# A change to a kernel

A Trainium2 kernel in Tile for eight cores. Each change is traced through the code before it is run; then its result is given, and at the end why.

## The inputs

From the reference program:

~~~python
kernel_name = 'mk_macaron_d1_jaxref_r8_382a0a'
~~~

The reference program's inputs, by name, type and shape, before any split over the cores:

~~~text
L0_attn_x: bfloat16 [1, 1024, 256]
L0_attn_Wq: bfloat16 [256, 256]
L0_attn_Wk: bfloat16 [256, 64]
L0_attn_Wv: bfloat16 [256, 64]
L0_attn_Wo: bfloat16 [256, 256]
L0_attn_bo: bfloat16 [256]
L0_ffn_router_weight: bfloat16 [8, 256]
L0_ffn_e_score_correction_bias: bfloat16 [8]
L0_ffn_gate_w: bfloat16 [8, 176, 256]
L0_ffn_up_w: bfloat16 [8, 176, 256]
L0_ffn_down_w: bfloat16 [8, 256, 176]
L0_ffn_shared_gate_w: bfloat16 [352, 256]
L0_ffn_shared_up_w: bfloat16 [352, 256]
L0_ffn_shared_down_w: bfloat16 [256, 352]
~~~

## The kernel

This version passes the check below.

~~~python
import concourse.bass as bass
from concourse import mybir
BF = mybir.dt.bfloat16
F32 = mybir.dt.float32
ACT = mybir.ActivationFunctionType
ALU = mybir.AluOpType
AX = mybir.AxisListType
G8 = [list(range(8))]
NEG = -1.0e30
CORES = ("core_a", "core_b", "hbm")
def input_shard_spec():
    return {
        "L0_attn_x": (None, CORES, None),
        "L0_ffn_gate_w": (CORES, None, None),
        "L0_ffn_up_w": (CORES, None, None),
        "L0_ffn_down_w": (CORES, None, None),
    }
def kernel(tc, ins, outs):
    nc = tc.nc
    out = outs[0][:]
    ins = {k: v[:] for k, v in ins.items()}
    gate_w, up_w, down_w = ins["L0_ffn_gate_w"], ins["L0_ffn_up_w"], ins["L0_ffn_down_w"]
    sgw, suw, sdw = ins["L0_ffn_shared_gate_w"], ins["L0_ffn_shared_up_w"], ins["L0_ffn_shared_down_w"]
    EN = mybir.EngineType
    with (
        tc.sbuf_pool(name="const", bufs=1) as cp,
        tc.sbuf_pool(name="work", bufs=2) as wp,
        tc.psum_pool(name="psR", bufs=4) as psR,
        tc.psum_pool(name="psT", bufs=2) as psT,
        tc.psum_pool(name="psY", bufs=2) as psY,
        tc.manual_schedule(),
    ):
        gn = cp.tile([128, 256], BF, name="gn")
        un = cp.tile([128, 256], BF, name="un")
        ln_ = cp.tile([96, 256], BF, name="lnat")
        dn = cp.tile([128, 2, 176], BF, name="dn")
        x = cp.tile([128, 256], BF, name="x")
        rwn = cp.tile([8, 256], BF, name="rwn")
        biasb = cp.tile([128, 8], BF, name="biasb")
        sgn = cp.tile([128, 2, 256], BF, name="sgn")
        sun = cp.tile([128, 2, 256], BF, name="sun")
        sgl = cp.tile([128, 256], BF, name="sgl")
        sul = cp.tile([128, 256], BF, name="sul")
        sdn = cp.tile([128, 2, 384], BF, name="sdn")
        wq = cp.tile([128, 2, 256], BF, name="wq")
        wk = cp.tile([128, 2, 64], BF, name="wk")
        wv = cp.tile([128, 2, 64], BF, name="wv")
        wo = cp.tile([128, 2, 256], BF, name="wo")
        bo = cp.tile([128, 256], BF, name="bo")
        nc.scalar.dma_start(out=x[:], in_=ins["L0_attn_x"][0])
        nc.sync.dma_start(out=gn[:], in_=gate_w[0, 0:128, :])
        nc.scalar.dma_start(out=un[:], in_=up_w[0, 0:128, :])
        nc.sync.dma_start(out=rwn[:], in_=ins["L0_ffn_router_weight"])
        nc.scalar.preload_act_table_set("natural_log_exp_and_others")
        nc.sync.dma_start(out=dn[:], in_=down_w[0].rearrange("(p j) i -> p j i", j=2))
        nc.sync.dma_start(out=biasb[:], in_=ins["L0_ffn_e_score_correction_bias"].partition_broadcast(128))
        nc.sync.dma_start(out=sgn[:], in_=sgw[0:256, :].rearrange("(p j) h -> p j h", j=2))
        nc.sync.dma_start(out=sgl[0:96, :], in_=sgw[256:352, :])
        nc.sync.dma_start(out=ln_[0:48, :], in_=gate_w[0, 128:176, :])
        nc.sync.dma_start(out=ln_[48:96, :], in_=up_w[0, 128:176, :])
        nc.sync.dma_start(out=sun[:], in_=suw[0:256, :].rearrange("(p j) h -> p j h", j=2))
        nc.sync.dma_start(out=sul[0:96, :], in_=suw[256:352, :])
        nc.sync.dma_start(out=sdn[:, :, 0:352], in_=sdw.rearrange("(p j) i -> p j i", j=2))
        def attention_loads():
            for t in (wq, wk, wv, wo, bo):
                nc.gpsimd.memset(t[0:1, 0:1] if len(t.shape) == 2 else t[0:1, 0, 0:1], 0.0)
            nc.sync.dma_start(out=wq[:], in_=ins["L0_attn_Wq"].rearrange("(k p) m -> p k m", p=128))
            nc.sync.dma_start(out=wk[:], in_=ins["L0_attn_Wk"].rearrange("(k p) m -> p k m", p=128))
            nc.sync.dma_start(out=wv[:], in_=ins["L0_attn_Wv"].rearrange("(k p) m -> p k m", p=128))
            nc.sync.dma_start(out=wo[:], in_=ins["L0_attn_Wo"].rearrange("(k p) m -> p k m", p=128))
            nc.sync.dma_start(out=bo[:], in_=ins["L0_attn_bo"].partition_broadcast(128))
        ident = cp.tile([128, 128], BF, name="ident")
        ownG = cp.tile([128, 2, 128], BF, name="ownG")
        ownU = cp.tile([128, 2, 128], BF, name="ownU")
        ownL = cp.tile([128, 16, 2, 2, 3], BF, name="ownL")
        ownD = cp.tile([128, 256], BF, name="ownD")
        ownE = cp.tile([16, 3, 256], BF, name="ownE")
        aG = cp.tile([128, 8, 2, 128], BF, name="aG")
        aU = cp.tile([128, 8, 2, 128], BF, name="aU")
        aL = cp.tile([128, 8, 16, 2, 2, 3], BF, name="aL")
        aD = cp.tile([128, 8, 256], BF, name="aD")
        aE = cp.tile([128, 3, 256], BF, name="aE")
        eps = cp.tile([128, 1], F32, name="eps")
        c256 = cp.tile([128, 128], BF, name="c256")
        ntri = cp.tile([128, 8, 8], F32, name="ntri")
        def ptile(y=False):
            return (psY if y else psT).tile([128, 8, 128], BF, name="pt", tag="y" if y else "pt")
        wqp = cp.tile([128, 2, 4, 4, 32], BF, name="wqp")
        wkv = cp.tile([128, 2, 4, 32], BF, name="wkv")
        va = cp.tile([128, 2, 4, 17], BF, name="va")
        mkq = cp.tile([128, 2, 128], BF, name="mkq")
        core0 = cp.tile([128, 8], F32, name="core0")
        negid = cp.tile([128, 128], BF, name="negid")
        ones = cp.tile([128, 1], BF, name="ones")
        x1 = cp.tile([128, 256], F32, name="x1")
        x1b = cp.tile([128, 256], F32, name="x1b")
        weights = tc.collective(replica_groups=G8, shared_outs=[aG[:], aU[:], aL[:], aD[:], aE[:]], sems=5)
        cc1 = weights.__enter__()
        nc.vector.memset(ident[:], 1.0)
        nc.gpsimd.affine_select(out=ident[:], in_=ident[:], compare_op=ALU.is_equal, fill=0.0, base=0, pattern=[[-1, 128]], channel_multiplier=1)
        nc.vector.memset(eps[:], 1e-5)
        nc.vector.memset(c256[:], 1.0 / 256)
        nc.vector.memset(ntri[:], -1e-36)
        nc.vector.memset(sgl[96:128, :], 0.0)
        nc.vector.memset(sul[96:128, :], 0.0)
        nc.vector.memset(sdn[:, :, 352:384], 0.0)
        nc.gpsimd.affine_select(out=ntri[:], in_=ntri[:], compare_op=ALU.is_gt, fill=0.0, base=0, pattern=[[1, 8], [-1, 8]], channel_multiplier=0)
        nc.vector.memset(mkq[:], 1.0)
        nc.vector.memset(core0[:], 0.0)
        nc.vector.memset(core0[:, 0:1], 1.0)
        nc.vector.memset(ones[:], 1.0)
        nc.vector.memset(va[:], 1.0)
        nc.gpsimd.affine_select(out=mkq[:, 0, :], in_=mkq[:, 0, :], compare_op=ALU.is_gt, fill=0.0, base=0, pattern=[[-1, 128]], channel_multiplier=1)
        nc.gpsimd.affine_select(out=mkq[:, 1, :], in_=mkq[:, 1, :], compare_op=ALU.is_ge, fill=0.0, base=0, pattern=[[1, 128]], channel_multiplier=-1)
        pid = nc.vector.partition_id()
        slot = (pid + 7) % 8
        def warm(n, cols=512, pool=None):
            warm_ps = (pool or psT).tile([128, cols], F32, name="warm", tag="r" if pool is psR else "pt")
            for _ in range(n):
                nc.tensor.matmul(warm_ps[:], lhsT=ident[:], rhs=ident[:].unsqueeze(1).to_broadcast([128, cols // 128, 128]), start=True, stop=True)
        def own_in(nat, own):
            pt = ptile()
            for k in range(2):
                nc.tensor.transpose(pt[:, k, :], nat[:, 128 * k : 128 * k + 128], ident[:])
            nc.vector.tensor_copy(own[:], pt[:, 0:2, :])
        def raw_transposed():
            px = ptile(True)
            for k in range(2):
                nc.tensor.transpose(px[:, k, :], x[:, 128 * k : 128 * k + 128], ident[:])
            return px
        def own_left():
            pt = ptile()
            for k in range(2):
                nc.tensor.transpose(pt[:, k, 0:96], ln_[:, 128 * k : 128 * k + 128], ident[0:96, 0:96])
            for k in range(2):
                nc.vector.tensor_copy(ownL[:, :, k, :, :], pt[:, k, 0:96].rearrange("p (m c i) -> p i m c", m=2, c=3))
        def own_down():
            pt = ptile()
            for j in range(2):
                nc.tensor.transpose(pt[:, j, :], dn[:, j, 0:128], ident[:])
            return lambda: nc.scalar.copy(ownD[:].rearrange("p (j f) -> p j f", j=2), pt[:, 0:2, :])
        def own_down_left():
            pt = ptile(True)
            for kk in range(3):
                for j in range(2):
                    nc.tensor.transpose(pt[0:16, 2 * kk + j, :], dn[:, j, 128 + 16 * kk : 144 + 16 * kk], ident[:])
            nc.scalar.copy(ownE[:].rearrange("p k (j f) -> p (k j) f", j=2), pt[0:16, 0:6, :])
        def send_weights(names):
            s = cc1.sems
            sends = {
                "G": (aG, aG[:], ownG[:], "R p k f -> S p R k f"),
                "U": (aU, aU[:], ownU[:], "R p k f -> S p R k f"),
                "L": (aL, aL[:].rearrange("p r i k m c -> p r (i k m c)"), ownL[:].rearrange("p i k m c -> p (i k m c)"), "R p f -> S p R f"),
                "D": (aD, aD[:], ownD[:], "R p f -> S p R f"),
                "E": (aE, aE[:], ownE[:], "R p k f -> S (R p) k f"),
            }
            for n in names:
                t, o, i, e = sends[n]
                sem = s["GULDE".index(n)]
                inc = cc1.remote_dma_broadcast_einops(o, i, remote_sem=sem, repeat=e)
                cc1.wait_inc(sem, inc, acquire=[t[:]])
            if "E" in names:
                weights.__exit__(None, None, None)
        def masks():
            nc.vector.tensor_scalar(negid[:], ident[:], NEG, None, op0=ALU.mult)
            nc.vector.tensor_scalar(mkq[:, 1, :], mkq[:, 1, :], core0[:, bass.ds(pid, 1)], None, op0=ALU.max)
        def rstd_of(src):
            st = wp.tile([128, 6], F32, name="st")
            mv = wp.tile([128, 2], F32, name="mv")
            ln = wp.tile([128, 1], F32, name="ln")
            rs = wp.tile([128, 1], F32, name="rs")
            nc.vector.bn_stats(st[:], src)
            nc.vector.bn_aggr(mv[:], st[:])
            nc.scalar.activation(ln[:], mv[:, 1:2], ACT.Ln, bias=eps[:])
            nc.scalar.activation(rs[:], ln[:], ACT.Exp, scale=-0.5)
            return mv, rs
        def transpose2(src, dst):
            n = src.shape[1] // 128
            pt = ptile()
            for k in range(n):
                nc.tensor.transpose(pt[:, k, :], src[:, 128 * k : 128 * k + 128], ident[:])
            nc.vector.tensor_copy(dst, pt[:, 0:n, :])
        nrw = cp.tile([128, 2, 8], F32, name="nrw")
        rT = cp.tile([128, 2, 8], BF, name="rT")
        bias32 = cp.tile([128, 8], F32, name="bias32")
        ident32 = cp.tile([128, 128], F32, name="ident32")
        def router_weights():
            pt = ptile()
            for k in range(2):
                nc.tensor.transpose(pt[:, k, 0:8], rwn[:, 128 * k : 128 * k + 128], ident[0:8, 0:8])
            nc.vector.tensor_copy(rT[:], pt[:, 0:2, 0:8])
            warm(4, 128, psR)
            pl = psT.tile([128, 8], F32, name="pl", tag="pt")
            for k in range(2):
                nc.tensor.matmul(pl[:], lhsT=c256[:], rhs=rT[:, k, :], start=(k == 0), stop=(k == 1))
            nc.vector.tensor_tensor(nrw[:], pl[:].unsqueeze(1).to_broadcast([128, 2, 8]), rT[:], op=ALU.subtract)
        sgT = cp.tile([128, 2, 3, 128], BF, name="sgT")
        suT = cp.tile([128, 2, 3, 128], BF, name="suT")
        sdT = cp.tile([128, 3, 256], BF, name="sdT")
        def shared_in(m):
            nat, left, T, copy = ((sgn, sgl, sgT, nc.scalar.copy), (sun, sul, suT, nc.vector.tensor_copy))[m]
            pt = ptile()
            for k in range(2):
                for j in range(2):
                    nc.tensor.transpose(pt[:, 3 * k + j, :], nat[:, j, 128 * k : 128 * k + 128], ident[:])
                nc.tensor.transpose(pt[:, 3 * k + 2, :], left[:, 128 * k : 128 * k + 128], ident[:])
            return lambda: copy(T[:].rearrange("p k c f -> p (k c) f"), pt[:, 0:6, :])
        def shared_down():
            pt = ptile(True)
            for j in range(2):
                for c in range(2):
                    nc.tensor.transpose(pt[:, 2 * c + j, :], sdn[:, j, c : 256 : 2], ident[:])
                nc.tensor.transpose(pt[:, 4 + j, :], sdn[:, j, 256:384], ident[:])
            return lambda: nc.scalar.copy(sdT[:].rearrange("p c (j f) -> p (c j) f", j=2), pt[:, 0:6, :])
        def wtile(m, k, c):
            if c < 8:
                return (aG, aU)[m][:, c, k, :]
            if c < 11:
                return aL[:, :, :, k, m, c - 8].rearrange("p r i -> p (r i)")
            return (sgT, suT)[m][:, k, c - 11, :]
        def dtile(c):
            if c < 8:
                return aD[:, c, :]
            if c < 11:
                return aE[:, c - 8, :]
            return sdT[:, c - 11, :]
        def ffn(src, dst, first, after_normalised=None):
            xT32 = wp.tile([128, 2, 128], F32, name="xT32")
            xh = wp.tile([128, 256], BF, name="xh")
            xT = wp.tile([128, 2, 128], BF, name="xT")
            ex = wp.tile([128, 8], F32, name="ex")
            def stats():
                return rstd_of(src)
            groups = ((11, 3), (0, 4), (4, 4), (8, 3)) if first else ((11, 2), (0, 4), (4, 4), (8, 3), (13, 1))
            pg, pu, hs = {}, {}, {}
            def project(m, gi):
                c0, n = groups[gi]
                p = psR.tile([128, 4, 128], F32, name="pp", tag="r")
                (pg, pu)[m][gi] = p
                for c in range(c0, c0 + n):
                    for k in range(2):
                        nc.tensor.matmul(p[:, c - c0, :], lhsT=wtile(m, k, c), rhs=xT[:, k, :], start=(k == 0), stop=(k == 1))
            sgs, us = {}, {}
            def silu(gi):
                c0, n = groups[gi]
                sgs[gi] = wp.tile([128, 4, 128], BF, name="sg%d" % gi)
                nc.scalar.activation(sgs[gi][:, 0:n, :], pg[gi][:, 0:n, :], ACT.Silu)
            def up_copy(gi):
                c0, n = groups[gi]
                us[gi] = wp.tile([128, 4, 128], BF, name="us%d" % gi)
                nc.scalar.copy(us[gi][:, 0:n, :], pu[gi][:, 0:n, :])
            def gated(gi):
                c0, n = groups[gi]
                hs[gi] = wp.tile([128, 4, 128], BF, name="h%d" % c0)
                nc.vector.tensor_tensor(hs[gi][:, 0:n, :], sgs[gi][:, 0:n, :], us.get(gi, pu[gi])[:, 0:n, :], op=ALU.mult)
            def weighted(gi):
                c0, n = groups[gi]
                w = cwb[:, c0 : c0 + n, :] if c0 < 8 else cwb[:, 8:9, :].to_broadcast([128, 3, 128])
                nc.vector.tensor_tensor(hs[gi][:, 0:n, :], hs[gi][:, 0:n, :], w, op=ALU.mult)
            def down(gi):
                c0, n = groups[gi]
                y, a, b = (ysr[0][:], 11, 13) if c0 >= 11 else (ysr[1][:], 0, 10)
                for c in range(c0, c0 + n):
                    nc.tensor.matmul(y, lhsT=hs[gi][:, c - c0, :], rhs=dtile(c), start=(c == a), stop=(c == b))
            w0 = wp.tile([128, 8], F32, name="w0")
            ws = wp.tile([128, 1], F32, name="ws")
            wr = wp.tile([128, 1], F32, name="wr")
            xs = wp.tile([128, 256], F32, name="xs")
            cwb = wp.tile([128, 9, 128], BF, name="cwb")
            def normalised():
                nc.vector.tensor_scalar(xh[:], src, mv[:, 0:1], rs[:], op0=ALU.subtract, op1=ALU.mult)
            def logits():
                pl = psT.tile([128, 8], F32, name="pl", tag="pt")
                for k in range(2):
                    nc.tensor.matmul(pl[:], lhsT=xT32[:, k, :], rhs=nrw[:, k, :], start=(k == 0), stop=(k == 1))
                nc.scalar.activation(ex[:], pl[:], ACT.Exp, scale=rs[:])
                if not first:
                    nc.scalar.preload_act_table(ACT.Silu)
            def rank(v, n):
                df = wp.tile([128, n, n], F32, name="df%d" % n)
                rk = wp.tile([128, n], F32, name="rk%d" % n)
                nc.vector.tensor_tensor(df[:], v.unsqueeze(1).to_broadcast([128, n, n]), v.unsqueeze(2).to_broadcast([128, n, n]), op=ALU.subtract)
                nc.vector.tensor_tensor(df[:], df[:], ntri[:, 0:n, 0:n], op=ALU.is_gt)
                nc.vector.tensor_reduce(rk[:], df[:], axis=AX.X, op=ALU.add)
                return rk
            r = {}
            def route_groups(between=lambda: None):
                sc = wp.tile([128, 8], F32, name="sc")
                nc.vector.tensor_scalar(ex[:], ex[:], 1.0, None, op0=ALU.add)
                nc.vector.reciprocal(sc[:], ex[:])
                sf = wp.tile([128, 8], F32, name="sf")
                nc.vector.tensor_tensor(sf[:], sc[:], bias32[:], op=ALU.add)
                gs = wp.tile([128, 4], F32, name="gs")
                nc.vector.tensor_tensor(gs[:], sf[:, 0:8:2], sf[:, 1:8:2], op=ALU.add)
                between()
                r4 = rank(gs[:], 4)
                ms = wp.tile([128, 8], F32, name="ms")
                nc.vector.scalar_tensor_tensor(ms[:].rearrange("p (g b) -> p g b", b=2), r4[:].unsqueeze(2).to_broadcast([128, 4, 2]), 2.0, sf[:].rearrange("p (g b) -> p g b", b=2), op0=ALU.is_lt, op1=ALU.mult)
                r.update(sc=sc, ms=ms)
            def route_experts():
                sc, ms = r["sc"], r["ms"]
                r8 = rank(ms[:], 8)
                wx = wp.tile([128, 8, 16], BF, name="wx")
                nc.vector.scalar_tensor_tensor(wx[:], r8[:].unsqueeze(2).to_broadcast([128, 8, 16]), 2.0, sc[:].unsqueeze(2).to_broadcast([128, 8, 16]), op0=ALU.is_lt, op1=ALU.mult)
                r.update(r8=r8, wx=wx)
            def expert_weights(parts):
                wx = r["wx"]
                for c0, n in parts:
                    pc = psT.tile([128, n, 128], F32, name="pc", tag="pt")
                    for c in range(c0, c0 + n):
                        l = wx[:, c, 0:1].to_broadcast([128, 128]) if c < 8 else wx[:].rearrange("p e i -> p (e i)")
                        nc.tensor.matmul(pc[:, c - c0, :], lhsT=l, rhs=ident[:], start=True, stop=True)
                    nc.scalar.copy(cwb[:, c0 : c0 + n, :], pc[:])
            def weight_sum(i):
                if i == 0:
                    nc.vector.scalar_tensor_tensor(w0[:], r["r8"][:], 2.0, r["sc"][:], op0=ALU.is_lt, op1=ALU.mult)
                elif i == 1:
                    nc.vector.tensor_reduce(ws[:], w0[:], axis=AX.X, op=ALU.add)
                elif i == 2:
                    nc.vector.tensor_scalar(ws[:], ws[:], 1e-20, 0.8, op0=ALU.add, op1=ALU.mult)
                else:
                    nc.vector.reciprocal(wr[:], ws[:])
            v = lambda t: t.rearrange("t (j p) -> t j p", j=2)
            def shared_sum():
                nc.vector.scalar_tensor_tensor(v(xs[:]), v(ysr[0][:]), 0.5, src.rearrange("t (p j) -> t j p", j=2), op0=ALU.mult, op1=ALU.add)
            if first:
                warm(6, 128, psR)
                own_in(gn, ownG)
                warm(2, 128, psR)
                mv, rs = stats()
                p32 = raw_transposed()
                nc.vector.tensor_copy(xT32[:], p32[:, 0:2, :])
                warm(2, 128, psR)
                router_weights()
                warm(3, 128, psR)
                own_in(un, ownU)
                normalised()
                send_weights("GU")
                warm(2, 128, psR)
                logits()
                warm(2, 128, psR)
                transpose2(xh[:], xT[:])
                nc.scalar.preload_act_table(ACT.Silu)
                copy_own_down = own_down()
                copy_own_down()
                nc.vector.tensor_copy(bias32[:], biasb[:])
                warm(2, 128, psR)
                project(0, 1)
                route_groups(own_left)
                project(0, 2)
                silu(1)
                silu(2)
                copy_gate = shared_in(0)
                copy_gate()
                copy_up = shared_in(1)
                project(1, 1)
                project(1, 2)
                own_down_left()
                send_weights("LDE")
                project(0, 0)
                silu(0)
                route_experts()
                copy_up()
                gated(1)
                expert_weights(((0, 4), (4, 4)))
                copy_down = shared_down()
                gated(2)
                masks()
                project(1, 0)
                project(0, 3)
                project(1, 3)
                copy_down()
                silu(3)
                expert_weights(((8, 1),))
                weight_sum(0)
                weighted(1)
                weight_sum(1)
                weighted(2)
                gated(0)
                weight_sum(2)
                gated(3)
                weight_sum(3)
                weighted(3)
                ysr = [None, psY.tile([128, 256], F32, name="yr", tag="y")]
                down(1)
                down(2)
                ysr[0] = psY.tile([128, 256], F32, name="ys", tag="y")
                down(0)
                shared_sum()
                down(3)
            else:
                p32 = psT.tile([128, 2, 128], F32, name="p32", tag="pt")
                for k in range(2):
                    nc.tensor.transpose(p32[:, k, :], src[:, 128 * k : 128 * k + 128], ident32[:])
                mv, rs = stats()
                nc.scalar.copy(xT32[:], p32[:])
                warm(2, 512, psR)
                normalised()
                if after_normalised is not None:
                    after_normalised()
                logits()
                transpose2(xh[:], xT[:])
                warm(1, 256, psR)
                for gi in (1, 2):
                    project(0, gi)
                    project(1, gi)
                silu(1)
                up_copy(1)
                silu(2)
                project(0, 3)
                project(1, 3)
                up_copy(2)
                silu(3)
                route_groups()
                route_experts()
                gated(1)
                gated(2)
                expert_weights(((0, 4), (4, 4)))
                project(0, 0)
                project(1, 0)
                gated(3)
                expert_weights(((8, 1),))
                project(0, 4)
                project(1, 4)
                silu(0)
                silu(4)
                weight_sum(0)
                weighted(1)
                ysr = [psY.tile([128, 256], F32, name="ysr", tag="y") for _ in range(2)]
                down(1)
                weight_sum(1)
                weighted(2)
                down(2)
                weighted(3)
                weight_sum(2)
                gated(0)
                weight_sum(3)
                gated(4)
                down(3)
                down(0)
                down(4)
                shared_sum()
            nc.vector.scalar_tensor_tensor(dst.rearrange("t (p j) -> t j p", j=2), v(ysr[1][:]), wr[:], v(xs[:]), op0=ALU.mult, op1=ALU.add)
        def attention_constants():
            nc.gpsimd.memset(wqp[:], 0.0)
            attention_loads()
            nc.gpsimd.tensor_copy(ident32[:], ident[:])
            nc.gpsimd.tensor_copy(wkv[:, :, :, 0:16], wk[:].rearrange("p k (g d) -> p k g d", g=4))
            nc.gpsimd.tensor_copy(wkv[:, :, :, 16:32], wv[:].rearrange("p k (g d) -> p k g d", g=4))
        ffn(x[:], x1[:], True)
        attention_constants()
        nc.scalar.preload_act_table_set("natural_log_exp_and_others")
        for k in range(2):
            nc.scalar.mul(wqp[:, k, :, :, 0:16], wq[:, k, :].rearrange("p (g r d) -> p r g d", g=4, r=4), 0.25)
        banks = [[]]
        def masked_bank(b, g):
            ps = psR.tile([128, 4, 128], F32, name="ps", tag="r")
            banks[b].append(ps)
            nc.tensor.matmul(ps[:].rearrange("p a f -> p (a f)"), lhsT=negid[:], rhs=mkq[:, b, :].unsqueeze(1).to_broadcast([128, 4, 128]), start=True, stop=False)
        xa = cp.tile([128, 256], BF, name="xa")
        mv, rs = rstd_of(x1[:])
        nc.vector.tensor_scalar(xa[:], x1[:], mv[:, 0:1], rs[:], op0=ALU.subtract, op1=ALU.mult)
        nc.vector.tensor_tensor(x1b[:], x1[:], bo[:], op=ALU.add)
        for g in range(4):
            masked_bank(0, g)
        warm(2)
        xaT = cp.tile([128, 2, 128], BF, name="xaT")
        transpose2(xa[:], xaT[:])
        kv = cp.tile([128, 128], BF, name="kv")
        kvo = cp.tile([128, 128], BF, name="kvo")
        every = cp.tile([128, 8, 128], BF, name="every")
        pk = psT.tile([128, 128], F32, name="pk", tag="pt")
        for k in range(2):
            nc.tensor.matmul(pk[:], lhsT=wkv[:, k, :, :].rearrange("p g d -> p (g d)"), rhs=xaT[:, k, :], start=(k == 0), stop=(k == 1))
        nc.vector.tensor_copy(kvo[:], pk[:])
        with tc.collective(replica_groups=G8, shared_outs=[every[:]], sems=1) as cc:
            (recv,) = cc.sems
            inc = cc.remote_dma_broadcast_einops(every[:], kvo[:], remote_sem=recv, repeat="R p f -> S p R f")
            cc.wait_inc(recv, inc, acquire=[every[:]])
        pq = psT.tile([128, 4, 128], F32, name="pq", tag="pt")
        qT = cp.tile([128, 4, 128], BF, name="qT")
        for r in range(4):
            for k in range(2):
                nc.tensor.matmul(pq[:, r, :], lhsT=wqp[:, k, r, :, :].rearrange("p g d -> p (g d)"), rhs=xaT[:, k, :], start=(k == 0), stop=(k == 1))
        nc.scalar.copy(qT[:], pq[:])
        warm(2)
        po = [psY.tile([128, 8, 17], F32, name="po", tag="y") for _ in range(2)]
        pT = cp.tile([128, 2, 4, 4, 128], BF, name="pT")
        def score(b, g):
            o = 32 * g
            nc.tensor.matmul(banks[b][g][:].rearrange("p a f -> p (a f)"), lhsT=(kvo, kv)[b][o : o + 32, :], rhs=qT[o : o + 32, :, :].rearrange("p r f -> p (r f)"), start=False, stop=True, tile_position=(o, 0))
        def weight(b, g):
            nc.scalar.activation(pT[:, b, g, :, :], banks[b][g][:], ACT.Exp)
        def value_rows(b):
            pt = ptile()
            nc.tensor.transpose(pt[:, 0, :], (kvo, kv)[b][:], ident[:])
            nc.vector.tensor_copy(va[:, b, :, 0:16], pt[:, 0, :].rearrange("p (g d) -> p g d", g=4)[:, :, 16:32])
        def values(b, g):
            for r in range(4):
                nc.tensor.matmul(po[g // 2][:, 4 * (g % 2) + r, :], lhsT=pT[:, b, g, r, :], rhs=va[:, b, g, :], start=(b + g % 2 + r == 0), stop=(b + g % 2 + r == 5))
        for g in range(4):
            score(0, g)
        for g in range(4):
            weight(0, g)
        value_rows(0)
        warm(2)
        nc.vector.tensor_copy(kv[:], every[:, bass.ds(slot, 1), :].rearrange("p a f -> p (a f)"))
        value_rows(1)
        banks.append([])
        for g in (0, 2):
            masked_bank(1, g)
            masked_bank(1, g + 1)
            score(1, g)
            score(1, g + 1)
            weight(1, g)
            weight(1, g + 1)
        for g in range(4):
            values(0, g)
        warm(1, 512, psR)
        rden = cp.tile([128, 16], F32, name="rden")
        at = cp.tile([128, 256], BF, name="at")
        atT = cp.tile([128, 2, 128], BF, name="atT")
        x2 = cp.tile([128, 256], F32, name="x2")
        def normalise(po, hf):
            a = slice(8 * hf, 8 * hf + 8)
            nc.vector.reciprocal(rden[:, a], po[:, :, 16])
            nc.vector.tensor_tensor(at[:, 128 * hf : 128 * hf + 128].rearrange("p (h d) -> p h d", h=8), po[:, :, 0:16], rden[:, a].unsqueeze(2).to_broadcast([128, 8, 16]), op=ALU.mult)
        def project_out(pw, hf):
            pt = ptile()
            nc.tensor.transpose(pt[:, 0, :], at[:, 128 * hf : 128 * hf + 128], ident[:])
            nc.vector.tensor_copy(atT[:, hf, :], pt[:, 0, :])
            nc.tensor.matmul(pw[:], lhsT=atT[:, hf, :], rhs=wo[:, hf, :], start=(hf == 0), stop=(hf == 1))
        rng = cp.tile([128, 16], F32, name="rng")
        far = cp.tile([128, 1], F32, name="far")
        safe = cp.tile([128, 1], BF, name="safe")
        cnt = cp.tile([1, 1], mybir.dt.int32, name="cnt")
        values(1, 0)
        values(1, 1)
        normalise(po[0], 0)
        nc.vector.tensor_tensor(rng[:, 0:8], rden[:, 0:8], po[0][:, :, 16], op=ALU.max)
        values(1, 2)
        warm(1)
        values(1, 3)
        pt = ptile()
        nc.tensor.transpose(pt[:, 0, :], at[:, 0:128], ident[:])
        normalise(po[1], 1)
        nc.vector.tensor_tensor(rng[:, 8:16], rden[:, 8:16], po[1][:, :, 16], op=ALU.max)
        nc.vector.tensor_copy(atT[:, 0, :], pt[:, 0, :])
        warm(1)
        pt2 = ptile()
        nc.tensor.transpose(pt2[:, 0, :], at[:, 128:256], ident[:])
        nc.vector.tensor_copy(atT[:, 1, :], pt2[:, 0, :])
        nc.vector.tensor_reduce(far[:], rng[:], axis=AX.X, op=ALU.max)
        nc.vector.tensor_scalar(safe[:], far[:], 1e25, None, op0=ALU.is_lt)
        pw = psY.tile([128, 256], F32, name="pw", tag="y")
        for k in range(2):
            nc.tensor.matmul(pw[:], lhsT=atT[:, k, :], rhs=wo[:, k, :], start=(k == 0), stop=(k == 1))
        pc = psT.tile([1, 1], F32, name="pc", tag="pt")
        warm(1, 512, psR)
        nc.tensor.matmul(pc[:], lhsT=safe[:], rhs=ones[:], start=True, stop=True)
        nc.vector.tensor_tensor(x2[:], pw[:], x1b[:], op=ALU.add)
        nc.scalar.copy(cnt[:], pc[:])
        warm(1, 512, psR)
        x3 = cp.tile([128, 256], BF, name="x3")
        loaded = []
        def load_count():
            loaded.append(nc.values_load(cnt[0:1, 0:1], min_val=0, max_val=128, skip_runtime_bounds_check_because="a count of 128 partitions"))
        ffn(x2[:], x3[:], False, load_count)
        with tc.If(loaded[0] != 128, preferred_fallthrough_block=False):
            pf = psY.tile([128, 16, 17], F32, name="pf", tag="y")
            for hp in range(8):
                g, r0 = hp // 2, 2 * (hp % 2)
                o = 32 * g
                ps = psR.tile([128, 2, 2, 128], F32, name="pf2", tag="r")
                for b in range(2):
                    nc.tensor.matmul(ps[:, :, b, :], lhsT=mkq[:, b, :], rhs=negid[:].unsqueeze(1).to_broadcast([128, 2, 128]), start=(b == 0), stop=False)
                for b in range(2):
                    ks = (kvo, kv)[b][o : o + 32, :]
                    for a in range(2):
                        nc.tensor.matmul(ps[:, a, b, :], lhsT=qT[o : o + 32, r0 + a, :], rhs=ks, start=False, stop=(a + b == 2), tile_position=(o, 0))
                nm = wp.tile([128, 2], F32, name="nm")
                nc.vector.tensor_reduce(nm[:], ps[:].rearrange("p a b f -> p a (b f)"), axis=AX.X, op=ALU.max)
                nc.vector.tensor_scalar(nm[:], nm[:], -1.0, None, op0=ALU.mult)
                pe = wp.tile([128, 2, 2, 128], BF, name="pe")
                for a in range(2):
                    nc.scalar.activation(pe[:, a, :, :], ps[:, a, :, :], ACT.Exp, bias=nm[:, a : a + 1])
                pt = ptile()
                for a in range(2):
                    for b in range(2):
                        nc.tensor.transpose(pt[:, 2 * a + b, :], pe[:, a, b, :], ident[:])
                pet = wp.tile([128, 4, 128], BF, name="pet")
                nc.vector.tensor_copy(pet[:], pt[:, 0:4, :])
                for a in range(2):
                    for b in range(2):
                        nc.tensor.matmul(pf[:, 4 * g + r0 + a, :], lhsT=pet[:, 2 * a + b, :], rhs=va[:, b, g, :], start=(b == 0), stop=(b == 1))
            pw = psT.tile([128, 256], F32, name="pw2", tag="pt")
            for hf in range(2):
                normalise(pf[:, 8 * hf : 8 * hf + 8, :], hf)
                project_out(pw, hf)
            nc.vector.tensor_tensor(x2[:], pw[:], x1b[:], op=ALU.add)
            ffn(x2[:], x3[:], False)
        allx = cp.tile([128, 8, 256], BF, name="allx")
        with tc.collective(replica_groups=G8, shared_outs=[allx[:]], sems=2) as cc:
            for i in range(2):
                a = slice(64 * i, 64 * i + 64)
                inc = cc.remote_dma_broadcast_einops(allx[a], x3[a, :], remote_sem=cc.sems[i], repeat="R p f -> S p R f")
                cc.wait_inc(cc.sems[i], inc, acquire=[allx[a]])
        o = out[0].rearrange("(r p) f -> p r f", p=128)
        nc.sync.dma_start(out=o[0:64], in_=allx[0:64])
        nc.scalar.dma_start(out=o[64:128], in_=allx[64:128])
~~~

## The check

Each version is built for the chip and then run in the instruction-level simulator with its race detector on. The run must end, and the outputs must be finite and agree with the reference within bounds. A version can fail by a data race, a semaphore race, a deadlock, NaN or inf, wrong values, a read of memory that it has not written, or a refusal by the build. The simulator fills memory that was never written with NaN and refuses most reads of bytes that still belong to an earlier tile. Tile gives a tile its slot at its first write; tiles of one tag take their slots in the order in which the code first writes them, while other ready work may be reordered; a deadlock over slots is found when the kernel is built.

## Change 1, to the kernel above

~~~diff
--- before.py
+++ after.py
@@ -25,7 +25,7 @@
     with (
         tc.sbuf_pool(name="const", bufs=1) as cp,
         tc.sbuf_pool(name="work", bufs=2) as wp,
-        tc.psum_pool(name="psR", bufs=4) as psR,
+        tc.psum_pool(name="psR", bufs=1) as psR,
         tc.psum_pool(name="psT", bufs=2) as psT,
         tc.psum_pool(name="psY", bufs=2) as psY,
         tc.manual_schedule(),
@@ -89,6 +89,7 @@
         wkv = cp.tile([128, 2, 4, 32], BF, name="wkv")
         va = cp.tile([128, 2, 4, 17], BF, name="va")
         mkq = cp.tile([128, 2, 128], BF, name="mkq")
+        mk3 = cp.tile([128, 2, 64], BF, name="mk3")
         core0 = cp.tile([128, 8], F32, name="core0")
         negid = cp.tile([128, 128], BF, name="negid")
         ones = cp.tile([128, 1], BF, name="ones")
@@ -114,10 +115,15 @@
         nc.gpsimd.affine_select(out=mkq[:, 1, :], in_=mkq[:, 1, :], compare_op=ALU.is_ge, fill=0.0, base=0, pattern=[[1, 128]], channel_multiplier=-1)
         pid = nc.vector.partition_id()
         slot = (pid + 7) % 8
+        R = psR.tile([128, 4, 512], F32, name="R")
+        turns = [0]
+        def rbank():
+            turns[0] += 1
+            return R[:, (turns[0] - 1) % 4, :]
         def warm(n, cols=512, pool=None):
-            warm_ps = (pool or psT).tile([128, cols], F32, name="warm", tag="r" if pool is psR else "pt")
+            warm_ps = rbank()[:, 0:cols] if pool is psR else psT.tile([128, cols], F32, name="warm", tag="pt")[:]
             for _ in range(n):
-                nc.tensor.matmul(warm_ps[:], lhsT=ident[:], rhs=ident[:].unsqueeze(1).to_broadcast([128, cols // 128, 128]), start=True, stop=True)
+                nc.tensor.matmul(warm_ps, lhsT=ident[:], rhs=ident[:].unsqueeze(1).to_broadcast([128, cols // 128, 128]), start=True, stop=True)
         def own_in(nat, own):
             pt = ptile()
             for k in range(2):
@@ -235,7 +241,7 @@
             pg, pu, hs = {}, {}, {}
             def project(m, gi):
                 c0, n = groups[gi]
-                p = psR.tile([128, 4, 128], F32, name="pp", tag="r")
+                p = rbank().rearrange("p (c f) -> p c f", c=4)
                 (pg, pu)[m][gi] = p
                 for c in range(c0, c0 + n):
                     for k in range(2):
@@ -439,12 +445,19 @@
                 down(3)
                 down(0)
                 down(4)
-                shared_sum()
-            nc.vector.scalar_tensor_tensor(dst.rearrange("t (p j) -> t j p", j=2), v(ysr[1][:]), wr[:], v(xs[:]), op0=ALU.mult, op1=ALU.add)
+            src_v, dst_v = src.rearrange("t (p j) -> t j p", j=2), dst.rearrange("t (p j) -> t j p", j=2)
+            if first:
+                nc.vector.scalar_tensor_tensor(dst_v, v(ysr[1][:]), wr[:], v(xs[:]), op0=ALU.mult, op1=ALU.add)
+            else:
+                nc.vector.scalar_tensor_tensor(v(xs[:]), v(ysr[1][:]), wr[:], src_v, op0=ALU.mult, op1=ALU.add)
+                nc.vector.scalar_tensor_tensor(dst_v, v(ysr[0][:]), 0.5, v(xs[:]), op0=ALU.mult, op1=ALU.add)
         def attention_constants():
             nc.gpsimd.memset(wqp[:], 0.0)
             attention_loads()
             nc.gpsimd.tensor_copy(ident32[:], ident[:])
+            nc.gpsimd.tensor_copy(mk3[:, 1, :], mkq[:, 1, 0:64])
+            nc.gpsimd.tensor_copy(mk3[0:64, 0, :], mkq[0:64, 0, 0:64])
+            nc.gpsimd.tensor_copy(mk3[64:128, 0, :], mkq[64:128, 1, 64:128])
             nc.gpsimd.tensor_copy(wkv[:, :, :, 0:16], wk[:].rearrange("p k (g d) -> p k g d", g=4))
             nc.gpsimd.tensor_copy(wkv[:, :, :, 16:32], wv[:].rearrange("p k (g d) -> p k g d", g=4))
         ffn(x[:], x1[:], True)
@@ -452,17 +465,17 @@
         nc.scalar.preload_act_table_set("natural_log_exp_and_others")
         for k in range(2):
             nc.scalar.mul(wqp[:, k, :, :, 0:16], wq[:, k, :].rearrange("p (g r d) -> p r g d", g=4, r=4), 0.25)
-        banks = [[]]
-        def masked_bank(b, g):
-            ps = psR.tile([128, 4, 128], F32, name="ps", tag="r")
-            banks[b].append(ps)
-            nc.tensor.matmul(ps[:].rearrange("p a f -> p (a f)"), lhsT=negid[:], rhs=mkq[:, b, :].unsqueeze(1).to_broadcast([128, 4, 128]), start=True, stop=False)
+        XS = R[:].rearrange("p g (t r f) -> p g t r f", t=2, r=4)
+        flat = lambda t: t.rearrange("p a f -> p (a f)")
+        lo, hi = slice(0, 64), slice(64, 128)
+        def masked_group(g):
+            nc.tensor.matmul(XS[:, g], lhsT=negid[:], rhs=mk3[:].unsqueeze(2).to_broadcast([128, 2, 4, 64]), start=True, stop=False)
         xa = cp.tile([128, 256], BF, name="xa")
         mv, rs = rstd_of(x1[:])
         nc.vector.tensor_scalar(xa[:], x1[:], mv[:, 0:1], rs[:], op0=ALU.subtract, op1=ALU.mult)
         nc.vector.tensor_tensor(x1b[:], x1[:], bo[:], op=ALU.add)
         for g in range(4):
-            masked_bank(0, g)
+            masked_group(g)
         warm(2)
         xaT = cp.tile([128, 2, 128], BF, name="xaT")
         transpose2(xa[:], xaT[:])
@@ -477,46 +490,58 @@
             (recv,) = cc.sems
             inc = cc.remote_dma_broadcast_einops(every[:], kvo[:], remote_sem=recv, repeat="R p f -> S p R f")
             cc.wait_inc(recv, inc, acquire=[every[:]])
-        pq = psT.tile([128, 4, 128], F32, name="pq", tag="pt")
+        pq = (psY.tile([128, 4, 64], F32, name="pq", tag="y"), psT.tile([128, 4, 64], F32, name="pq", tag="pt"))
         qT = cp.tile([128, 4, 128], BF, name="qT")
-        for r in range(4):
-            for k in range(2):
-                nc.tensor.matmul(pq[:, r, :], lhsT=wqp[:, k, r, :, :].rearrange("p g d -> p (g d)"), rhs=xaT[:, k, :], start=(k == 0), stop=(k == 1))
-        nc.scalar.copy(qT[:], pq[:])
-        warm(2)
-        po = [psY.tile([128, 8, 17], F32, name="po", tag="y") for _ in range(2)]
-        pT = cp.tile([128, 2, 4, 4, 128], BF, name="pT")
-        def score(b, g):
-            o = 32 * g
-            nc.tensor.matmul(banks[b][g][:].rearrange("p a f -> p (a f)"), lhsT=(kvo, kv)[b][o : o + 32, :], rhs=qT[o : o + 32, :, :].rearrange("p r f -> p (r f)"), start=False, stop=True, tile_position=(o, 0))
-        def weight(b, g):
-            nc.scalar.activation(pT[:, b, g, :, :], banks[b][g][:], ACT.Exp)
+        for h in (1, 0):
+            for r in range(4):
+                for k in range(2):
+                    nc.tensor.matmul(pq[h][:, r, :], lhsT=wqp[:, k, r, :, :].rearrange("p g d -> p (g d)"), rhs=xaT[:, k, (lo, hi)[h]], start=(k == 0), stop=(k == 1))
+        nc.scalar.copy(qT[:, :, hi], pq[1][:])
+        nc.vector.tensor_copy(qT[:, :, lo], pq[0][:])
+        pO = cp.tile([128, 4, 4, 64], BF, name="pO")
+        pP = cp.tile([128, 4, 2, 4, 64], BF, name="pP")
+        own = [p.tile([128, 2, 4, 64], F32, name="own", tag=t) for p, t in ((psT, "pt"), (psY, "y"))]
+        for half in range(2):
+            nc.tensor.matmul(own[half][:].rearrange("p b a f -> p (b a) f"), lhsT=negid[:], rhs=mkq[:, 0, hi].unsqueeze(1).to_broadcast([128, 8, 64]), start=True, stop=False)
+        def score(out_, keys, qs, g, col, last):
+            o = slice(32 * g, 32 * g + 32)
+            nc.tensor.matmul(flat(out_), lhsT=keys[o], rhs=qT[o, :, qs], start=False, stop=last, tile_position=(32 * g, col))
         def value_rows(b):
-            pt = ptile()
+            pt = ptile(b == 0)
             nc.tensor.transpose(pt[:, 0, :], (kvo, kv)[b][:], ident[:])
             nc.vector.tensor_copy(va[:, b, :, 0:16], pt[:, 0, :].rearrange("p (g d) -> p g d", g=4)[:, :, 16:32])
-        def values(b, g):
+        def values_own(g):
             for r in range(4):
-                nc.tensor.matmul(po[g // 2][:, 4 * (g % 2) + r, :], lhsT=pT[:, b, g, r, :], rhs=va[:, b, g, :], start=(b + g % 2 + r == 0), stop=(b + g % 2 + r == 5))
+                h = 4 * (g % 2) + r
+                nc.tensor.matmul(po[g // 2][hi, h, :], lhsT=pO[:, g, r, :], rhs=va[:, 0, g, :], start=(h == 0), stop=False, tile_position=(0, 64))
+        def values(g):
+            for r in range(4):
+                h = 4 * (g % 2) + r
+                nc.tensor.matmul(po[g // 2][lo, h, :], lhsT=pP[lo, g, 0, r, :], rhs=va[lo, 0, g, :], start=(h == 0), stop=False, tile_position=(0, 0))
+                nc.tensor.matmul(po[g // 2][hi, h, :], lhsT=pP[hi, g, 0, r, :], rhs=va[hi, 1, g, :], start=False, stop=(h == 7), tile_position=(64, 64))
+            for r in range(4):
+                h = 4 * (g % 2) + r
+                nc.tensor.matmul(po[g // 2][lo, h, :], lhsT=pP[:, g, 1, r, :], rhs=va[:, 1, g, :], start=False, stop=(h == 7), tile_position=(0, 0))
+        for g in (0, 2):
+            score(own[g // 2][:, 0], kvo, hi, g, 0, False)
         for g in range(4):
-            score(0, g)
+            score(XS[lo, g, 0], kvo[:, lo], lo, g, 0, False)
+        for g in (1, 3):
+            score(own[g // 2][:, 1], kvo, hi, g, 0, True)
+        for half in range(2):
+            nc.scalar.activation(pO[:, 2 * half : 2 * half + 2], own[half][:], ACT.Exp)
+        value_rows(0)
+        warm(1)
+        nc.vector.tensor_copy(kv[:], every[:, bass.ds(slot, 1), :].rearrange("p a f -> p (a f)"))
         for g in range(4):
-            weight(0, g)
-        value_rows(0)
-        warm(2)
-        nc.vector.tensor_copy(kv[:], every[:, bass.ds(slot, 1), :].rearrange("p a f -> p (a f)"))
-        value_rows(1)
-        banks.append([])
-        for g in (0, 2):
-            masked_bank(1, g)
-            masked_bank(1, g + 1)
-            score(1, g)
-            score(1, g + 1)
-            weight(1, g)
-            weight(1, g + 1)
+            score(XS[hi, g, 0], kv[:, hi], hi, g, 64, False)
+            score(XS[:, g, 1], kv, lo, g, 0, True)
+            nc.scalar.activation(pP[:, g].rearrange("p t r f -> p (t r f)"), R[:, g], ACT.Exp)
+            if g == 1:
+                value_rows(1)
+        po = [psY.tile([128, 8, 17], F32, name="po", tag="y") for _ in range(2)]
         for g in range(4):
-            values(0, g)
-        warm(1, 512, psR)
+            values_own(g)
         rden = cp.tile([128, 16], F32, name="rden")
         at = cp.tile([128, 256], BF, name="at")
         atT = cp.tile([128, 2, 128], BF, name="atT")
@@ -534,13 +559,13 @@
         far = cp.tile([128, 1], F32, name="far")
         safe = cp.tile([128, 1], BF, name="safe")
         cnt = cp.tile([1, 1], mybir.dt.int32, name="cnt")
-        values(1, 0)
-        values(1, 1)
+        values(0)
+        values(1)
         normalise(po[0], 0)
         nc.vector.tensor_tensor(rng[:, 0:8], rden[:, 0:8], po[0][:, :, 16], op=ALU.max)
-        values(1, 2)
+        values(2)
         warm(1)
-        values(1, 3)
+        values(3)
         pt = ptile()
         nc.tensor.transpose(pt[:, 0, :], at[:, 0:128], ident[:])
         normalise(po[1], 1)
@@ -571,7 +596,7 @@
             for hp in range(8):
                 g, r0 = hp // 2, 2 * (hp % 2)
                 o = 32 * g
-                ps = psR.tile([128, 2, 2, 128], F32, name="pf2", tag="r")
+                ps = rbank().rearrange("p (a b f) -> p a b f", a=2, b=2)
                 for b in range(2):
                     nc.tensor.matmul(ps[:, :, b, :], lhsT=mkq[:, b, :], rhs=negid[:].unsqueeze(1).to_broadcast([128, 2, 128]), start=(b == 0), stop=False)
                 for b in range(2):
@@ -579,7 +604,7 @@
                     for a in range(2):
                         nc.tensor.matmul(ps[:, a, b, :], lhsT=qT[o : o + 32, r0 + a, :], rhs=ks, start=False, stop=(a + b == 2), tile_position=(o, 0))
                 nm = wp.tile([128, 2], F32, name="nm")
-                nc.vector.tensor_reduce(nm[:], ps[:].rearrange("p a b f -> p a (b f)"), axis=AX.X, op=ALU.max)
+                nc.vector.tensor_reduce(nm[:], ps.rearrange("p a b f -> p a (b f)"), axis=AX.X, op=ALU.max)
                 nc.vector.tensor_scalar(nm[:], nm[:], -1.0, None, op0=ALU.mult)
                 pe = wp.tile([128, 2, 2, 128], BF, name="pe")
                 for a in range(2):
~~~

### Trace

1. The diff in order.
 - psR goes to bufs=1, with one tile `R` [128,4,512] F32 (4 banks). `rbank()` hands out banks by turn to `warm`, `project` and the fallback.
 - `mk3` is a new bf16 mask [128,2,64], filled by GpSimd copies.
 - The second ffn drops `shared_sum` for two fused adds at its end.
 - `masked_group` and `XS` put the four score groups in `R`'s banks.
 - pq is split into query halves (tags y, pt). `own` is two tiles (pt, y). `pO` and `pP` replace `pT`.
 - `score`, `values_own` and `values` are rewritten with tile positions, and `po` is allocated later.
 - The fallback reads `rbank()`.

2. PSUM space. `R` holds 4 x 512 x 4 = 8192 bytes per partition, 4 banks. psT and psY take 2 each, so 8 of 8. `own` is 2 x 4 x 64 x 4 = 2048 bytes, one bank. It fits.

3. Could a rotated bank be overwritten before a read that stands later in the text? One tile has no slot release, so only program order protects it. First ffn: eight `warm` calls take turns 0-7. project(0,1) is turn 8 (bank 0), (0,2) bank 1, then silu(1) and silu(2) read both. (1,1) is bank 2, (1,2) bank 3, (0,0) bank 0 after silu(1). gated(1) and gated(2) read banks 2 and 3. Then (1,0) takes bank 1, (0,3) bank 2, (1,3) bank 3. The later reads, silu(3), gated(0) and gated(3), precede `masked_group`. Every overwrite follows its reads.

4. The same for the second ffn. Turns 16 and 17 are the late psR `warm` calls, 18 and 19 the ffn's own. (0,1),(1,1),(0,2),(1,2) take banks 0-3. silu(1), up_copy(1) and silu(2) precede (0,3) in bank 0 and (1,3) in bank 1. up_copy(2) reads bank 3 and silu(3) bank 0. (0,0) goes to bank 2, (1,0) to bank 3. gated(3) reads bank 1 before (1,4) takes it, and (0,4) takes bank 0 after silu(3). gated(0) reads bank 3 and gated(4) bank 1, with no later write between. In the fallback each `ps` is consumed in its own trip. This closes by textual order.

5. Final sums. First `xs = ysr[1]*wr + src_v`, then `dst_v = ysr[0]*0.5 + xs`. That is the same sum as before, and `xs` is viewed as (j p) in both lines. Each instruction has one PSUM tensor input, the number the Trainium skill's PSUM page allows VectorE.

6. Masks. mkq[:,0] is 1 where key > query; mkq[:,1] is 1 where query >= key, or everywhere on core 0. Low queries need own keys 0-63 and all previous keys; high queries need all own keys and previous keys 64-127. mk3[0:64,0] is own low/low, mk3[64:128,0] previous high/high, mk3[:,1] previous/low. Those are exactly the unmasked blocks. All three copies cover `mk3`, and they follow `masks()` in the text. GpSimd touches SBUF only.

7. Score shapes and bits. `masked_group(g)` writes [128,2,4,64] = 512 columns with start=True, which sets bits on all four quadrants. `score(XS[lo,g,0], kvo[:,lo], lo, ...)` has K=32, M=64, N=256 at column 0. The hi score lands on partitions 64-127 with column 64; t=1 has M=128. The moving operand qT[o,:,qs] is [32,4,64] against 256 flat columns: equal counts. All add onto the mask. Does `warm(2)` or `warm(1)` between clear an open bank? They default to psT, and the psR ones come after the Exp reads. Not disturbed.

8. `own[half]` is masked whole with mkq[:,0,hi] repeated 8 times. g=0 and 1 write own[0][:,0] and [:,1]; g=2 and 3 write own[1]. The Exp writes pO[:,2*half:2*half+2], so the index is g = 2*half+b. It matches `pO[:, g, r, :]`.

9. Slots. Tag y: pq[0], own[1], value_rows(0)'s tile, po[0], po[1], pw. Tag pt, from pk to value_rows(1): pk, pq[1], own[0], warm, value_rows(1). value_rows(0) can take pq[0]'s slot after its copy to qT lo, earlier on VectorE. po[0] and po[1] can take the slots that own[1]'s Exp and the va copy free. own[0] can take pk's after its copy, and warm(1) pq[1]'s after the scalar copy. value_rows(1) can take warm's slot, or own[0]'s after its Exp. Every release depends only on earlier text, so no cycle forms. The one `every` wait keeps its `wait_inc`.

10. po accumulation. `values_own` with h==0 clears quadrants 2-3 of the bank; h=1..7 find clear bits and overwrite. `values` at h==0 clears quadrants 0-1, t=0 overwrites, t=1 adds. High rows add `pP[hi, g, 0]` with va[hi,1]. The skill's PSUM page keeps the zero region to the quadrants written, so the low start spares the open high sums. All 128 partitions and all 8 heads are written before `normalise`. The sums are the right keys: low = own low + all previous, high = all own + previous high.

11. Row tiles in one bank. In `values` the (0,0) 64-row matmul and the (64,64) one are adjacent and go to one po bank. Can they collide? The skill's PSUM page measures the error for different row tiles in one bank x quadrant, and calls different quadrants clean for pairs of two different engines; AWS's wording there is stricter, per bank. Here one writes partitions 0-63, the other 64-127. If that holds for two row tiles too, they do not meet. Where one quadrant pair gets two shapes, the 128-row and 64-row tiles share subarrays.

12. own[0] gets row tile 0 (g=0) and later row tile 32 (g=1), in the same quadrants. Between them stand own g=2 and four XS scores. XS g=0 uses row tile 0 again, so it queues behind own g=0; TensorE matmuls start and complete in program order (TensorE page), so own g=1 starts after XS g=0 starts streaming. This separates the two streams, though on timing rather than a wait. A residual risk remains. XS banks use one row tile 32g each.

13. pP[:,g] is fed by R[:,g] after the t=1 score; bank g is read by ScalarE while TensorE writes bank g+1. Different banks. The If branch still finds kvo, kv, qT and va complete.

14. Weighing: values, slots, masks and bank rotation all close. The riskiest access is the pair of row tiles sharing po and own banks, closed by disjoint partitions in `values` and by the XS scores between `own` g=0 and g=1. The forecast is a pass, with a PSUM bank conflict as the main alternative.

Verdict before the run: it passes the check (chance of passing: 75 in 100).

### Result

The version failed with a data race.

~~~text
concourse.bass_interp.WorkerRaceCondition: Worker process crashed during simulation: 2 (exit code 1), 3 (exit code 1), 4 (exit code 1), 5 (exit code 1), 6 (exit code 1), 8 (exit code 1)
Worker 2 raised bass_rust.PsumBankConflict: PSUM bank conflict (core 1): PE WRITE(own_529) and the earlier PE WRITE(own_529) both use PSUM bank 5, partitions 0-31, and nothing orders them: the earlier instruction is PE instruction #344 and engine PE is only synchronized with PE instructions through #338. PSUM collision: two Tensor Engine matmuls from different row tiles (stationary operands at SBUF partitions 0 and 32, tiling mode 32x128) write the same PSUM bank quadrant (partitions 0-127 and 0-127) without ordering. The PE array runs different row tiles of one tiling mode concurrently; on tr [cut]
Prior Instruction I-533 :  PE Matmult wait:S[Activation_88]>=19 out=[dt.float32@own_529_set:[[512, 128], [1, 256]]] in=[dt.bfloat16@qT_508_set+64:[[512, 32], [128, 4], [1, 64]], dt.bfloat16@kvo_496_set:[[128, 32], [1, 128]]] start_tensor_calc=False stop_tensor_calc=False tile_size=(32, 128) tile_position=(0, 0) ldweights=False  layer=timed_kernel
Current Instruction I-539 :  PE Matmult out=[dt.float32@own_529_set+256:[[512, 128], [1, 256]]] in=[dt.bfloat16@qT_508_set+16448:[[512, 32], [128, 4], [1, 64]], dt.bfloat16@kvo_496_set+4096:[[128, 32], [1, 128]]] start_tensor_calc=False stop_tensor_calc=True tile_size=(32, 128) tile_position=(32, 0) ldweights=False  update:S[PE_88]+=9 layer=timed_kernel
Prior Instruction Traceback:
File "kernel.py", line 526, in kernel
score(own[g // 2][:, 0], kvo, hi, g, 0, False)
File "kernel.py", line 508, in score
nc.tensor.matmul(flat(out_), lhsT=keys[o], rhs=qT[o, :, qs], start=False, stop=last, tile_position=(32 * g, col))
~~~

## Trying a fix

Step 12 found this. I-533 is `own[0]` g=0, row tile 0; I-539 is g=1, row tile 32: both write bank 5. The same slip holds for g=2 and g=3 in `own[1]`. The repair tried here puts a wait between the row tiles; an Exp of the first group supplies it.

~~~diff
--- before.py
+++ after.py
@@ -525,10 +525,10 @@
         for g in (0, 2):
             score(own[g // 2][:, 0], kvo, hi, g, 0, False)
+            nc.scalar.activation(pO[:, g], own[g // 2][:, 0], ACT.Exp)
         for g in range(4):
             score(XS[lo, g, 0], kvo[:, lo], lo, g, 0, False)
         for g in (1, 3):
             score(own[g // 2][:, 1], kvo, hi, g, 0, True)
-        for half in range(2):
-            nc.scalar.activation(pO[:, 2 * half : 2 * half + 2], own[half][:], ACT.Exp)
+            nc.scalar.activation(pO[:, g], own[g // 2][:, 1], ACT.Exp)
         value_rows(0)
         warm(1)
~~~

Exp of g=0 waits for its score, and the g=1 score waits for that Exp, because Tile serializes two engines on one bank of a tile. The row tiles are then ordered by semaphores; g=2 and g=3 likewise. Has-written bits survive the read, and no space or slot changes. The new risk is the read inside an open group. A hidden fault in the `values` row tiles weighs more, but their quadrants are disjoint. Chance of passing: 82 in 100.

The patched version stopped with an error in the simulator.

~~~text
concourse.bass_interp.WorkerFailure: Worker process crashed during simulation: 1 (exit code 1), 2 (exit code 1), 3 (exit code 1), 5 (exit code 1), 6 (exit code 1), 7 (exit code 1), 8 (exit code 1)
Worker 1 raised RuntimeError: Attempt to read from psum tensor own_529 but that data is in the middle of an accumulation group.
(The other workers' errors are in this exception's `raised`, and on stderr.)
~~~

### A second try, on top of the first

The run does not refute the first cause, but its patch fell short: the Exp that supplies the wait reads an open group. The message refuses a read of `own_529` in the middle of an accumulation group. The mask matmul opens the whole bank with `start=True, stop=False`; the g=0 and g=2 scores go out with `last` False, and the added Exp reads their half before any stop. Only the g=1 and g=3 scores stop, later. This repair keeps the wait yet makes each half a finished group: mask, score with stop, Exp, then mask and score the other half. The second mask's `start=True` clears bits of the bank, but the first half's values have been read by then. Setting only the stop would leave the second score adding after a closed group, which is likely less safe.

~~~diff
--- before.py
+++ after.py
@@ -503,5 +503,5 @@
         own = [p.tile([128, 2, 4, 64], F32, name="own", tag=t) for p, t in ((psT, "pt"), (psY, "y"))]
         for half in range(2):
-            nc.tensor.matmul(own[half][:].rearrange("p b a f -> p (b a) f"), lhsT=negid[:], rhs=mkq[:, 0, hi].unsqueeze(1).to_broadcast([128, 8, 64]), start=True, stop=False)
+            nc.tensor.matmul(own[half][:, 0], lhsT=negid[:], rhs=mkq[:, 0, hi].unsqueeze(1).to_broadcast([128, 4, 64]), start=True, stop=False)
         def score(out_, keys, qs, g, col, last):
             o = slice(32 * g, 32 * g + 32)
@@ -524,9 +524,10 @@
                 nc.tensor.matmul(po[g // 2][lo, h, :], lhsT=pP[:, g, 1, r, :], rhs=va[:, 1, g, :], start=False, stop=(h == 7), tile_position=(0, 0))
         for g in (0, 2):
-            score(own[g // 2][:, 0], kvo, hi, g, 0, False)
+            score(own[g // 2][:, 0], kvo, hi, g, 0, True)
             nc.scalar.activation(pO[:, g], own[g // 2][:, 0], ACT.Exp)
         for g in range(4):
             score(XS[lo, g, 0], kvo[:, lo], lo, g, 0, False)
         for g in (1, 3):
+            nc.tensor.matmul(own[g // 2][:, 1], lhsT=negid[:], rhs=mkq[:, 0, hi].unsqueeze(1).to_broadcast([128, 4, 64]), start=True, stop=False)
             score(own[g // 2][:, 1], kvo, hi, g, 0, True)
             nc.scalar.activation(pO[:, g], own[g // 2][:, 1], ACT.Exp)
~~~

Each half of `own` is now opened, stopped and read before the other half opens, so no Exp meets an open group. The second mask shares the bank with the first Exp and waits for it, which still orders row tile 0 before 32 and 64 before 96. Column counts are 256 on both sides, and slots are unchanged. The remaining risk is a later fault, chiefly in the `values` row tiles or their interleaved starts and stops. Chance of passing: 80 in 100.

The patched version passed the check.

The run confirms that no bank conflict and no read of an open group remain; the patched version was not run on a chip. The patch cures the fault: the second mask waits for the first Exp, so each bank's row tiles are ordered by a real wait. It gives up issuing both scores of a bank before its Exp, and uses four Exps and four masks where two of each stood. The `values` lines needed no change.

## Why change 1 failed

Queue order does not order two row tiles of one tiling mode on one PSUM bank x quadrant; the Trainium skill's PSUM page leaves that to software. Before the change each g had its own bank. The page measured error 1004 for such writes at four or more columns, so a chip run could end so if they overlap. Second rule, of the simulator: no read inside an open group, though hardware allows a synchronised one.

The trace in hindsight. Step 12 reached the exact pair and let it pass: "This separates the two streams, though on timing rather than a wait." It kept a residual risk, but took in-order start and completion, with unrelated matmuls in between, as enough separation. No printed line of the failing version makes TensorE wait for the first score before it issues the second. `own[g // 2]` beside `tile_position=(32 * g, col)` showed it.

Step 14 then called the pair "closed" by the XS scores. Step 9's slot argument is beside the point here: both scores write one live tile, so no slot release separates them. Step 11 accepts a similar closeness in `values` because the two matmuls write partitions 0-63 and 64-127; the patched version keeps that code and passes in the simulator.

To carry over. When a change packs several row-tiled matmuls into one PSUM tile, list each one's row tile and bank x quadrant; two different row tiles of one tiling mode in the same bank x quadrant need a real wait or an explicit drain between them, and matmuls queued in between that carry no such wait are neither. If a read by another engine supplies the wait, as the Exp does here, the simulator also requires the accumulation group whose data it reads to be closed before that read.
